# walk2: extra TensorE matmuls in the second edge walk's per-batch step, using the turned one-hot tiles and the upper half of the node-spread PSUM banks

A Trainium2 kernel in raw Bass, reviewed for correctness before it was run.

## The reference

~~~python
import numpy as np
import jax
import jax.numpy as jnp
def _softmax(x, axis=-1):
    return jax.nn.softmax(x, axis=axis)
def _gelu(x):
    return jax.nn.gelu(x, approximate=True)
def _silu(x):
    return jax.nn.silu(x)
def _sigmoid(x):
    return jax.nn.sigmoid(x)
def _layernorm(x, axis=-1, eps=1e-05):
    m = jnp.mean(x, axis=axis, keepdims=True)
    v = jnp.var(x, axis=axis, keepdims=True)
    return (x - m) / jnp.sqrt(v + eps)
def _scatter_add(tgt, idx, src, axis=0):
    return tgt.at[idx].add(src)
def _segment_sum(src, seg, n):
    return jax.ops.segment_sum(src, seg, n)
kernel_name = 'mk_gps_d1_gnn_r8_5834b6'
def setup_inputs(seed: int=0):
    np.random.seed(seed)
    _w = jnp.asarray
    def _rec_inputs():
        import jax
        import jax.numpy as jnp
        _gk = jax.random.key(seed)
        x = -0.0001074 + 0.9999 * jax.random.normal(jax.random.fold_in(_gk, 1), (6250, 256), jnp.float32)
        _s = jax.random.randint(jax.random.fold_in(_gk, 2), (50000,), 0, 6250, jnp.int32)
        _d = jax.random.randint(jax.random.fold_in(_gk, 3), (50000,), 0, 6250, jnp.int32)
        _loop = jnp.arange(6250, dtype=jnp.int32)
        src = jnp.concatenate([_s, _d, _loop])
        dst = jnp.concatenate([_d, _s, _loop])
        _o = jnp.argsort(dst, stable=True)
        src = src[_o]
        dst = dst[_o]
        return (x, src, dst)
    x, src, dst = _rec_inputs()
    def _L0_gnn_setup():
        import jax, jax.numpy as jnp
        import numpy as np
        N_ENT = 6250
        N_EDGE = 62500
        D = 256
        H1, C1 = (8, 64)
        NEG_SLOPE = 0.2
        LN_EPS = 1e-05
        def _gat_conv(x, edge_index, W, att_src, att_dst, bias, heads, out_ch, concat):
            n = x.shape[0]
            loops = jnp.arange(n)
            src = jnp.concatenate([edge_index[0], loops])
            dst = jnp.concatenate([edge_index[1], loops])
            h = (x @ W).reshape(n, heads, out_ch)
            a_src = jnp.sum(h * att_src[None], axis=-1)
            a_dst = jnp.sum(h * att_dst[None], axis=-1)
            e = jax.nn.leaky_relu(a_src[src] + a_dst[dst], NEG_SLOPE)
            m = jax.lax.stop_gradient(jax.ops.segment_max(e, dst, num_segments=n))
            p = jnp.exp(e - m[dst])
            denom = jax.ops.segment_sum(p, dst, num_segments=n)
            alpha = p / denom[dst]
            out = jax.ops.segment_sum(h[src] * alpha[..., None], dst, num_segments=n)
            out = out.reshape(n, heads * out_ch) if concat else out.mean(axis=1)
            return out + bias
        key = jax.random.key(seed)
        ks = jax.random.split(key, 12)
        s = 0.05
        return {'edge_index': jax.random.randint(ks[0], (2, N_EDGE), 0, N_ENT), 'x': jax.random.normal(ks[1], (N_ENT, D), dtype=jnp.float32), 'ln_w': jnp.ones((D,), jnp.float32), 'ln_b': jnp.zeros((D,), jnp.float32), 'W1': jax.random.normal(ks[2], (D, H1 * C1), dtype=jnp.float32) * s, 'att_src1': jax.random.normal(ks[3], (H1, C1), dtype=jnp.float32) * s, 'att_dst1': jax.random.normal(ks[4], (H1, C1), dtype=jnp.float32) * s, 'b1': jnp.zeros((H1 * C1,), jnp.float32), 'W2': jax.random.normal(ks[5], (H1 * C1, D), dtype=jnp.float32) * s, 'att_src2': jax.random.normal(ks[6], (1, D), dtype=jnp.float32) * s, 'att_dst2': jax.random.normal(ks[7], (1, D), dtype=jnp.float32) * s, 'b2': jnp.zeros((D,), jnp.float32)}
    _L0_gnn_all = _L0_gnn_setup()
    _L0_gnn_in = {k: v for k, v in _L0_gnn_all.items() if k in ('ln_w', 'ln_b', 'W1', 'att_src1', 'att_dst1', 'b1', 'W2', 'att_src2', 'att_dst2', 'b2')}
    del _L0_gnn_all
    def _L0_mix_setup():
        import jax, jax.numpy as jnp
        import numpy as np
        DIM = 256
        HEADS = 4
        DIM_HEAD = 32
        NUM_MEM = 4
        HIDDEN = HEADS * DIM_HEAD
        SCALE = DIM_HEAD ** (-0.5)
        def rmsnorm(x, g):
            n = jnp.linalg.norm(x, axis=-1, keepdims=True)
            return x / jnp.maximum(n, 1e-12) * g * x.shape[-1] ** 0.5
        key = jax.random.key(seed)
        ks = jax.random.split(key, 8)
        B, N = (4, 2048)
        return {'x': jax.random.normal(ks[0], (B, N, DIM), jnp.float32), 't': jax.random.normal(ks[1], (B,), jnp.float32), 'w_qkv': jax.random.normal(ks[2], (DIM, 3 * HIDDEN), jnp.float32) * 0.02, 'mem_kv': jax.random.normal(ks[3], (2, HEADS, DIM_HEAD, NUM_MEM), jnp.float32), 'w_out': jax.random.normal(ks[4], (HIDDEN, DIM), jnp.float32) * 0.02, 'b_out': jnp.zeros((DIM,), jnp.float32), 'g_out': jnp.ones((DIM,), jnp.float32), 'g_pre': jnp.ones((DIM,), jnp.float32)}
    _L0_mix_all = _L0_mix_setup()
    _L0_mix_in = {k: v for k, v in _L0_mix_all.items() if k in ('t', 'w_qkv', 'mem_kv', 'w_out', 'b_out', 'g_out', 'g_pre')}
    del _L0_mix_all
    def _L0_ffn_setup():
        import math
        import jax, jax.numpy as jnp
        import numpy as np
        CAPACITY_FACTOR = 1.25
        key = jax.random.key(seed)
        ks = jax.random.split(key, 5)
        B, L, D, F, E = (8, 1024, 256, 1024, 8)
        h = jax.random.normal(ks[0], (B, L, D), dtype=jnp.float32)
        gate_w = jax.random.normal(ks[1], (D, E), dtype=jnp.float32) * 0.02
        gate_b = jnp.zeros((E,), dtype=jnp.float32)
        w1 = jax.random.normal(ks[2], (E, D, F), dtype=jnp.float32) * (1.0 / math.sqrt(D))
        b1 = jnp.zeros((E, F), dtype=jnp.float32)
        w2 = jax.random.normal(ks[3], (E, F, D), dtype=jnp.float32) * (1.0 / math.sqrt(F))
        b2 = jnp.zeros((E, D), dtype=jnp.float32)
        return {'h': h, 'gate_w': gate_w, 'gate_b': gate_b, 'w1': w1, 'b1': b1, 'w2': w2, 'b2': b2}
    _L0_ffn_all = _L0_ffn_setup()
    _L0_ffn_in = {k: v for k, v in _L0_ffn_all.items() if k in ('gate_w', 'gate_b', 'w1', 'b1', 'w2', 'b2')}
    del _L0_ffn_all
    return {'x': x, 'src': src, 'dst': dst, 'L0_gnn_ln_w': _L0_gnn_in['ln_w'], 'L0_gnn_ln_b': _L0_gnn_in['ln_b'], 'L0_gnn_W1': _L0_gnn_in['W1'], 'L0_gnn_att_src1': _L0_gnn_in['att_src1'], 'L0_gnn_att_dst1': _L0_gnn_in['att_dst1'], 'L0_gnn_b1': _L0_gnn_in['b1'], 'L0_gnn_W2': _L0_gnn_in['W2'], 'L0_gnn_att_src2': _L0_gnn_in['att_src2'], 'L0_gnn_att_dst2': _L0_gnn_in['att_dst2'], 'L0_gnn_b2': _L0_gnn_in['b2'], 'L0_mix_t': _L0_mix_in['t'], 'L0_mix_w_qkv': _L0_mix_in['w_qkv'], 'L0_mix_mem_kv': _L0_mix_in['mem_kv'], 'L0_mix_w_out': _L0_mix_in['w_out'], 'L0_mix_b_out': _L0_mix_in['b_out'], 'L0_mix_g_out': _L0_mix_in['g_out'], 'L0_mix_g_pre': _L0_mix_in['g_pre'], 'L0_ffn_gate_w': _L0_ffn_in['gate_w'], 'L0_ffn_gate_b': _L0_ffn_in['gate_b'], 'L0_ffn_w1': _L0_ffn_in['w1'], 'L0_ffn_b1': _L0_ffn_in['b1'], 'L0_ffn_w2': _L0_ffn_in['w2'], 'L0_ffn_b2': _L0_ffn_in['b2']}
def reference(x, src, dst, L0_gnn_ln_w, L0_gnn_ln_b, L0_gnn_W1, L0_gnn_att_src1, L0_gnn_att_dst1, L0_gnn_b1, L0_gnn_W2, L0_gnn_att_src2, L0_gnn_att_dst2, L0_gnn_b2, L0_mix_t, L0_mix_w_qkv, L0_mix_mem_kv, L0_mix_w_out, L0_mix_b_out, L0_mix_g_out, L0_mix_g_pre, L0_ffn_gate_w, L0_ffn_gate_b, L0_ffn_w1, L0_ffn_b1, L0_ffn_w2, L0_ffn_b2):
    import jax
    import jax.numpy as jnp
    def _L0_gnn_ref(edge_index, x, ln_w, ln_b, W1, att_src1, att_dst1, b1, W2, att_src2, att_dst2, b2):
        import jax, jax.numpy as jnp
        import numpy as np
        N_ENT = 6250
        N_EDGE = 62500
        D = 256
        H1, C1 = (8, 64)
        NEG_SLOPE = 0.2
        LN_EPS = 1e-05
        def _gat_conv(x, edge_index, W, att_src, att_dst, bias, heads, out_ch, concat):
            n = x.shape[0]
            loops = jnp.arange(n)
            src = jnp.concatenate([edge_index[0], loops])
            dst = jnp.concatenate([edge_index[1], loops])
            h = (x @ W).reshape(n, heads, out_ch)
            a_src = jnp.sum(h * att_src[None], axis=-1)
            a_dst = jnp.sum(h * att_dst[None], axis=-1)
            e = jax.nn.leaky_relu(a_src[src] + a_dst[dst], NEG_SLOPE)
            m = jax.lax.stop_gradient(jax.ops.segment_max(e, dst, num_segments=n))
            p = jnp.exp(e - m[dst])
            denom = jax.ops.segment_sum(p, dst, num_segments=n)
            alpha = p / denom[dst]
            out = jax.ops.segment_sum(h[src] * alpha[..., None], dst, num_segments=n)
            out = out.reshape(n, heads * out_ch) if concat else out.mean(axis=1)
            return out + bias
        mu = jnp.mean(x, axis=-1, keepdims=True)
        var = jnp.var(x, axis=-1, keepdims=True)
        h = (x - mu) / jnp.sqrt(var + LN_EPS) * ln_w + ln_b
        h = jax.nn.elu(_gat_conv(h, edge_index, W1, att_src1, att_dst1, b1, H1, C1, True))
        return _gat_conv(h, edge_index, W2, att_src2, att_dst2, b2, 1, D, False)
    def _L0_mix_ref(x, t, w_qkv, mem_kv, w_out, b_out, g_out, g_pre):
        import jax, jax.numpy as jnp
        import numpy as np
        DIM = 256
        HEADS = 4
        DIM_HEAD = 32
        NUM_MEM = 4
        HIDDEN = HEADS * DIM_HEAD
        SCALE = DIM_HEAD ** (-0.5)
        def rmsnorm(x, g):
            n = jnp.linalg.norm(x, axis=-1, keepdims=True)
            return x / jnp.maximum(n, 1e-12) * g * x.shape[-1] ** 0.5
        b, n, c = x.shape
        xn = rmsnorm(x, g_pre)
        qkv = xn @ w_qkv
        q, k, v = jnp.split(qkv, 3, axis=-1)
        def to_heads(z):
            return z.reshape(b, n, HEADS, DIM_HEAD).transpose(0, 2, 3, 1)
        q, k, v = map(to_heads, (q, k, v))
        mk = jnp.broadcast_to(mem_kv[0], (b, HEADS, DIM_HEAD, NUM_MEM))
        mv = jnp.broadcast_to(mem_kv[1], (b, HEADS, DIM_HEAD, NUM_MEM))
        k = jnp.concatenate([mk, k], axis=-1)
        v = jnp.concatenate([mv, v], axis=-1)
        q = jax.nn.softmax(q, axis=-2) * SCALE
        k = jax.nn.softmax(k, axis=-1)
        context = jnp.einsum('bhdn,bhen->bhde', k, v)
        out = jnp.einsum('bhde,bhdn->bhen', context, q)
        out = out.transpose(0, 3, 1, 2).reshape(b, n, HIDDEN)
        out = rmsnorm(out @ w_out + b_out, g_out)
        return out + x
    def _L0_ffn_ref(h, gate_w, gate_b, w1, b1, w2, b2):
        import math
        import jax, jax.numpy as jnp
        import numpy as np
        CAPACITY_FACTOR = 1.25
        B, L, D = h.shape
        E = gate_w.shape[1]
        T = B * L
        C = max(1, math.ceil(CAPACITY_FACTOR * T / E))
        x = h.reshape(T, D)
        logits = x @ gate_w + gate_b
        probs = jax.nn.softmax(logits, axis=-1)
        idx = jnp.argmax(probs, axis=-1)
        prb = jnp.take_along_axis(probs, idx[:, None], axis=1)[:, 0]
        one_hot = jax.nn.one_hot(idx, E, dtype=jnp.float32)
        pos = (jnp.cumsum(one_hot, axis=0) * one_hot).sum(-1).astype(jnp.int32) - 1
        kept = pos < C
        pos_safe = jnp.where(kept, pos, C)
        buf = jnp.zeros((E, C, D), dtype=h.dtype).at[idx, pos_safe].set(x, mode='drop')
        hmid = jax.nn.relu(jnp.einsum('ecd,edf->ecf', buf, w1) + b1[:, None, :])
        ybuf = jnp.einsum('ecf,efd->ecd', hmid, w2) + b2[:, None, :]
        pos_g = jnp.minimum(pos, C - 1)
        y_tok = ybuf[idx, pos_g] * (prb * kept)[:, None]
        y = y_tok.reshape(B, L, D)
        y = jnp.nan_to_num(y, nan=0.0, posinf=10000.0, neginf=-10000.0)
        return y
    edge_index = jnp.stack([src, dst])
    xn = _layernorm(x, axis=-1)
    x = x + _L0_gnn_ref(edge_index, xn, L0_gnn_ln_w, L0_gnn_ln_b, L0_gnn_W1, L0_gnn_att_src1, L0_gnn_att_dst1, L0_gnn_b1, L0_gnn_W2, L0_gnn_att_src2, L0_gnn_att_dst2, L0_gnn_b2) + _L0_mix_ref(xn[None], L0_mix_t, L0_mix_w_qkv, L0_mix_mem_kv, L0_mix_w_out, L0_mix_b_out, L0_mix_g_out, L0_mix_g_pre)[0]
    x = x + _L0_ffn_ref(_layernorm(x, axis=-1)[None], L0_ffn_gate_w, L0_ffn_gate_b, L0_ffn_w1, L0_ffn_b1, L0_ffn_w2, L0_ffn_b2)[0]
    return x
_drawn_inputs = setup_inputs
def setup_inputs(seed=0):
    import zlib
    import numpy as np
    out = dict(_drawn_inputs(seed))
    spreads = {'L0_gnn_ln_w': (1.0, 0.6),
     'L0_gnn_ln_b': (0.0, 0.1),
     'L0_gnn_b1': (0.0, 0.1),
     'L0_gnn_b2': (0.0, 0.1),
     'L0_mix_b_out': (0.0, 0.1),
     'L0_mix_g_out': (1.0, 0.2),
     'L0_mix_g_pre': (1.0, 0.6),
     'L0_ffn_gate_b': (0.0, 0.1),
     'L0_ffn_b1': (0.0, 0.8),
     'L0_ffn_b2': (0.0, 0.8)}
    factors = {'L0_gnn_att_src1': 3.736,
     'L0_gnn_att_dst1': 8.0,
     'L0_gnn_att_src2': 8.0,
     'L0_gnn_att_dst2': 8.0,
     'L0_mix_w_qkv': 8.0,
     'L0_mix_mem_kv': 8.0,
     'L0_mix_w_out': 8.0}
    for name, (base, spread) in spreads.items():
        noise = np.random.default_rng([zlib.crc32(name.encode()), seed]).standard_normal(out[name].shape)
        drawn = base * np.exp(spread * noise) if base else spread * noise
        out[name] = jnp.asarray(drawn.astype(out[name].dtype))
    for name, factor in factors.items():
        out[name] = (out[name] * factor).astype(out[name].dtype)
    return out
~~~

## The kernel before

This version passed the check below.

Parts that the change does not touch are left out, as marked.

~~~python
from contextlib import ExitStack
import math
import concourse.bass as bass
from concourse import mybir
F32 = mybir.dt.float32
I32 = mybir.dt.int32
BF16 = mybir.dt.bfloat16
ALU = mybir.AluOpType
ACT = mybir.ActivationFunctionType
X = mybir.AxisListType.X
RMAX = bass.bass_isa.ReduceOp.max
IndexOn = bass.IndirectOffsetOnAxis
P = 128
N, D = 6250, 256
TILES = -(-N // P)
NP = TILES * P
LAST = N - (TILES - 1) * P
E = 106250
GROUP = 2 * P
GROUPS = -(-E // GROUP)
CROSS = TILES - 1
STEPS = GROUPS + CROSS
SLOTS = 2 * GROUPS + CROSS
KT = 4
PG = GROUPS // KT
VPB = CROSS // KT
PAIRED, ALONE = PG // 2, VPB // 4
BLOCK = PAIRED + ALONE
SEAT = PAIRED // 2
HALF_SLOTS, HALF_STEPS = 4 * SEAT + VPB, 2 * SEAT + VPB
# ... lines 31 to 33 left out
HALF = 4 * C1 + 4
ROW1 = 2 * HALF
ROW2 = D + 2
SLOPE = 0.2
EPS = 1e-5
SPREAD = 60.0
BIG = 2.0 ** 100
MH, MD, MEM = 4, 32, 4
QK = MH * MD
KCH = -(-N // 512)
EXPERTS, FF = 8, 1024
CAP = -(-5 * N // (4 * EXPERTS))
CT = -(-CAP // P)
ROWX = 2 * D + 4
AT_W, AT_ID, AT_R, AT_NM = 2 * D, 2 * D + 1, 2 * D + 2, 2 * D + 3
REC = ROWX - D
NOBODY = float(1 << 20)
# ... lines 51 to 136 left out
def gps_program(nc, x, src, dst, ln_w, ln_b, W1, att_s1, att_d1, b1, W2, att_s2, att_d2, b2,
# ... lines 138 to 140 left out
    with root:
        def dram(name, shape):
            return nc.dram_tensor(name, shape, F32).ap()
# ... lines 144 to 152 left out
        def allocator(stack):
            def sb(name, shape, dt=F32):
                return stack.enter_context(nc.sbuf_tensor(name, shape, dt))
            def sem(name):
                taken.append(nc.alloc_semaphore(name=name))
# ... lines 158 to 160 left out
        PS = root.enter_context(nc.psum_tensor("PS", [P, 8, 512], F32))
# ... lines 162 to 166 left out
        SRC = sb("SRC", [P, SLOTS + VPB], I32)
        DST = sb("DST", [P, SLOTS + VPB])
        TK = sb("TK", [1, STEPS], I32)
# ... lines 170 to 172 left out
        with ExitStack() as mid:
# ... lines 174 to 178 left out
            ADM = sb1("ADM1", [P, TILES, 2 * H1])
            SELF = sb1("SELF1", [P, TILES, H1])
            ACC = sb1("ACC1", [P, TILES, ROW1])
# ... lines 182 to 191 left out
        with ExitStack() as tokens:
            sbt, _ = allocator(tokens)
            XR = sbt("XR", [P, TILES, ROWX])
# ... lines 195 to 197 left out
            with ExitStack() as mid:
                sb2, _ = allocator(mid)
                ADM = sb2("ADM2", [P, TILES, 2])
                SELF = sb2("SELF2", [P, TILES, 1])
                ACC = sb2("ACC2", [P, TILES, D + 1])
# ... lines 203 to 206 left out
                XB = flat[:, 0:size].rearrange("p (u j n) -> p u j n", u=2, j=CT)
                XN = flat[:, size:size + 2 * CT * D].rearrange("p (u j n) -> p u j n", u=2, j=CT)
# ... lines 209 to 211 left out
PIECES = (4, 6, 11, 12, 16)
SCALAR_OWN, FIRST_OWN = 12, 3
def front(nc, allocator, dev, ACC):
# ... lines 215 to 217 left out
    FROM = [sum(PIECES[:p]) for p in range(len(PIECES) + 1)]
    whole = TILES - 1
    with ExitStack() as st:
        sb, sem = allocator(st)
        xt = ACC[:, :, :].rearrange("p t c -> p (t c)")[:, TILES * (ROW1 - D):].rearrange("p (t d) -> p t d", d=D)
        Y = sb("Y", [P, 4, D])
        YT = sb("YT", [P, 4, 2, P])
        WA = sb("WA", [P, 2, ROW1 + 16])
# ... lines 226 to 240 left out
        SE, DE = sb("SE", [PG, KT, GROUP], I32), sb("DE", [PG, KT, GROUP], I32)
        SF, DF = sb("SF", [PG, KT, GROUP]), sb("DF", [PG, KT, GROUP])
        SEV, DEV = sb("SEV", [CROSS, P], I32), sb("DEV", [CROSS, P], I32)
        SFV, DFV = sb("SFV", [CROSS, P]), sb("DFV", [CROSS, P])
# ... lines 245 to 285 left out
        def _(pool):
# ... lines 287 to 292 left out
            pool.iota(iota_row[:, :], [[1, P]], base=0, channel_multiplier=0,
                      allow_small_or_imprecise_dtypes=True).then_inc(consts, 1)
            pool.iota(lane[:, :], [[0, 1]], base=0, channel_multiplier=1,
                      allow_small_or_imprecise_dtypes=True).then_inc(consts, 1)
            pool.wait_ge(slots_ready, 1)
            for part, table in ((SEV, src), (DEV, dst)):
# ... lines 299 to 343 left out
        def _(pe):
# ... lines 345 to 376 left out
            for t in range(TILES):
# ... lines 378 to 383 left out
                if t == 6:
                    pe.wait_ge(tiles_ready, 1)
                    pe.matmul(PS[:, 6, :], ones[0:1, :], tile_f[:, 0:512], start=True, stop=True)
                    pe.matmul(PS[:, 7, 0:2 * GROUPS - 512], ones[0:1, :], tile_f[:, 512:], start=True, stop=True).then_inc(tiles_spread, 1)
                if t == 34:
                    pe.wait_ge(edges_float, 1)
# ... lines 390 to 395 left out
            pe.wait_ge(ext_most, 1)
            pe.matmul(PS[:, 7, 0:2 * H1], extc[:, 0:1].to_broadcast([2 * H1, P]), ident[0:2 * H1, 0:2 * H1], start=True, stop=True)
        @block.vector
        def _(dve):
# ... lines 400 to 508 left out
            def extremes(j, a, b):
                dve.wait_ge(rows_ready, b)
                by_head = AD1[:, a:b, 0:H1].rearrange("p t h -> p h t")
                dve.tensor_reduce(ext[:, j, 0:H1], by_head, X, ALU.max)
                return dve.tensor_reduce(ext[:, j, H1:], by_head, X, ALU.min, negate=True)
            def some(t, first, per, p):
                a = FROM[p] + per * (t - first)
# ... lines 516 to 571 left out
def walk(nc, allocator, dev, layer, table, AD, ADM, SELF, ACC, arena=None):
    PS, ident, iota_row, ones, SRC, DST, TK = (dev[k] for k in (
        "PS", "ident", "iota_row", "ones", "SRC", "DST", "TK"))
    H, W = layer.heads, layer.wide
    tag = f"w{H}_"
    B = 4
    NB = SLOTS // B
    RING = 6
    assert SLOTS % B == 0
    with ExitStack() as st:
        sb, sem = allocator(st)
        place = sb if arena is None else carver(arena)
        G = place(tag + "G", [P, RING, B, layer.row])
        idx = sb(tag + "idx", [P, RING, B], I32)
        S = place(tag + "S", [P, RING, B, P])
        ident16 = sb(tag + "ident16", [P, P], BF16)
        ST = sb(tag + "ST", [P, 2, B, P], BF16)
        parts = sb(tag + "parts", [P, 3, TILES, 2 * H], BF16)
        rest = sb(tag + "rest", [P, TILES, 2 * H])
        Z = sb(tag + "Z", [P, 2, B, H])
        PW = sb(tag + "PW", [P, RING, B, H])
        SW = None if H > 1 else place(tag + "SW", [P, 2, B, P])
# ... lines 594 to 610 left out
        MX = sb("x" + tag + "MX", [P, TILES, H])
        XZ = sb("x" + tag + "Zb", [P, TILES, H])
# ... lines 613 to 617 left out
        XG = place("x" + tag + "Gx", [P, layer.row])
        xidx = sb("x" + tag + "idx", [P, 1], I32)
        XS = place("x" + tag + "Sx", [P, P])
# ... lines 621 to 660 left out
        def _(act):
            def stage(n, r):
                act.activation(idx[:, r, :], SRC[:, bass.ds(n * B, B)], ACT.Copy).then_inc(staged, 1)
            def copy_turned(n, r):
                act.wait_ge(turned, n + 1)
                if not isinstance(n, int) or n > 1:
                    act.wait_ge(spread, n - 1)
                act.activation(ST[:, r % 2, :, :], PS[:, 4 + r % 2, :].bitcast(BF16)[:, 0:B * P].rearrange("p (b q) -> p b q", b=B), ACT.Copy).then_inc(st_ready, 1)
            def weigh(n, r):
                act.wait_ge(z_ready, n + 1)
# ... lines 671 to 728 left out
        def _(pe):
# ... lines 730 to 738 left out
            def spread_nodes(b_, t=None):
# ... lines 740 to 745 left out
                for (_, j, slots), at in zip(steps_of(b_), t):
                    for b in slots:
                        for i in range(3):
                            last = pe.matmul(PS[:, 6 + r % 2, b * 2 * H:(b + 1) * 2 * H], ST[:, r % 2, b, :],
                                             parts[:, i, bass.ds(at, 1), :].rearrange("p a b -> p (a b)"), start=i == 0, stop=i == 2)
                last.then_inc(spread, 1)
# ... lines 752 to 777 left out
            with pe.If(pe.value_load(wide[0:1, 0:1], min_val=0, max_val=1) > 0):
                for s, _ in tiles(pe, 0, SLOTS, 1):
                    pe.wait_ge(cols, s + 1)
                    for h in range(H):
                        o = PS[:, h // 4, (h % 4) * P:(h % 4 + 1) * P]
                        pe.matmul(o, ones[:, :], diag[:, h, :], start=True, stop=False)
                        last = pe.matmul(o, off[:, :], ident[:, :], start=False, stop=True)
                    last.then_inc(spread_out, 1)
            pe.wait_ge(ident_ready, 1)
# ... lines 787 to 799 left out
        def _(dve):
# ... lines 801 to 849 left out
            def scale_own(a, b):
                for t in range(a, b):
                    feat = ACC[:, t, :].rearrange("p (a c) -> p a c", a=2)[:, :, 0:4 * C1].rearrange("p a (h c) -> p a h c", h=4)
                    weight = SELF[:, t, :].rearrange("p (a h) -> p a h", a=2)
                    dve.tensor_tensor(feat, feat, one(weight, 3, C1), ALU.mult).then_inc(own_scaled, 1)
            def step(b, hots=True, more=True):
                n, r, q = b.n, b.slot(RING), b.round(RING)
                scale(n + 1, (r + 1) % RING, 0)
# ... lines 858 to 941 left out
MIX = {"prepare": (2, 0, 1, 3), "keys": (5, TILES, 1, 5), "context": (59, 2 * (TILES // 4), 1, 5), "fold": (88, 0, 1, 5),
# ... lines 943 to 956 left out
def walk2(nc, allocator, dev, table, AD, ADM, SELF, ACC, XR, rings):
# ... lines 958 to 960 left out
    W = D + 1
    B = 4
    NB = SLOTS // B
    RING = 6
    HOT = 3
    PAIRS = MIX["context"][1] + 1
    assert SLOTS % B == 0
    with ExitStack() as st:
        sb, sem = allocator(st)
        place = carver(rings)
        G = place("w1_G", [P, RING, B, ROW2])
        SW = place("w1_SW", [P, 2, B, P])
        S = place("w1_S", [P, HOT, B, P // 2]).bitcast(BF16)
        HS = place("w1_HS", [P, 2, ROW2])
        idx = sb("w1_idx", [P, RING, B], I32)
        ident16 = sb("w1_ident16", [P, P], BF16)
        ST = sb("w1_ST", [P, 2, B, P], BF16)
        parts = sb("w1_parts", [P, 3, TILES, 2], BF16)
        rest = sb("w1_rest", [P, TILES, 2])
        Z = sb("w1_Z", [P, 2, B, 1])
        PW = sb("w1_PW", [P, RING, B, 1])
# ... lines 982 to 988 left out
        MX, XZ = sb("xw1_MX", [P, TILES, 1]), sb("xw1_Zb", [P, TILES, 1])
# ... lines 990 to 993 left out
        XG = early("xw1_Gx", [P, ROW2])
# ... lines 995 to 998 left out
        HALFWAY = TILES - 20
        blank = early("blank", [P, REC])
        XA = early("XA", [P, 6, D])
        YA = early("YA", [P, 2, D])
        YTA = early("YTA", [P, 2, 2, P])
        KE = early("KE", [P, N + MEM])
        V = early("V", [P, TILES, QK])
        KX = early("KX", [P, 2, 2 * P])
        EK = early("EK", [P, 2, 2, P])
        WR = early("WR", [P, 2, 3 * QK])
        WKV = early("WKV", [P, 2, 2 * QK])
        WO = early("WO", [P, D])
# ... lines 1011 to 1014 left out
        YC = sb("YC", [P, D])
        YT = sb("YTC", [P, 2, P])
        WQ = sb("WQ", [P, 2, QK])
        q = sb("q", [P, 2, QK])
        QT = sb("QT", [P, P])
# ... lines 1020 to 1105 left out
        def _(act):
            def stage(n, r):
                act.activation(idx[:, r, :], SRC[:, bass.ds(n * B, B)], ACT.Copy).then_inc(staged, 1)
            def copy_turned(n, r):
                act.wait_ge(turned, n + 1)
                if not isinstance(n, int) or n > 1:
                    act.wait_ge(spread, n - 1)
                act.activation(ST[:, r % 2, :, :], PS[:, 4 + r % 2, :].bitcast(BF16)[:, 0:B * P].rearrange("p (b q) -> p b q", b=B), ACT.Copy).then_inc(st_ready, 1)
            def weigh(n, r):
                act.wait_ge(z_ready, n + 1)
# ... lines 1116 to 1130 left out
                            act.wait_ge(a_kv, t.n - 1)
                        act.activation(YTA[:, t.slot(2), :, :], PS[:, 1, 0:2 * P].rearrange("p (k q) -> p k q", k=2), ACT.Copy).then_inc(a_yt, 1)
                def keep(t):
                    if t.among(TILES):
                        rows = LAST if t.fixed and t.base == TILES - 1 else P
                        act.wait_ge(a_kv, t.n + 1)
                        act.activation(KE[:, bass.ds(t.n * P, rows)], PS[:, 3, QK:QK + rows], ACT.Copy)
                        act.activation(V[0:rows, bass.ds(t.n, 1), :].rearrange("p a b -> p (a b)"), PS[0:rows, 3, 0:QK], ACT.Copy).then_inc(a_copied, 1)
                copy(a.back(2))
                keep(a.back(4))
                normal(a)
            def context(a):
                def exps(g):
                    if g.among(PAIRS):
                        w = LAST + MEM if g.fixed and g.base == PAIRS - 1 else 2 * P
                        if g.fixed and g.base == 0:
                            act.wait_ge(keys_max, 1)
                        if not g.fixed or g.base > 1:
                            act.wait_ge(b_turned, g.n - 1)
                        act.sem_inc(act_passed, 1)
                        act.activation(KX[:, g.slot(2), 0:w], KE[:, bass.ds(g.n * 2 * P, w)], ACT.Exp, bias=nkm[:, :],
                                       accum_out=kg[:, bass.ds(g.n, 1)]).then_inc(b_exp, 1)
                def copy(g):
                    if g.among(PAIRS):
                        rows, j = (LAST + MEM, 1) if g.fixed and g.base == PAIRS - 1 else (P, 2)
                        act.wait_ge(b_turned, g.n + 1)
                        if not g.fixed or g.base > 1:
                            act.wait_ge(b_used, g.n - 1)
                        act.activation(EK[0:rows, g.slot(2), 0:j, :], PS[0:rows, 1, 0:j * P].rearrange("p (j c) -> p j c", j=j), ACT.Copy).then_inc(b_ek, 1)
                copy(a.back(2))
                exps(a)
            def queries(a, phase):
                def normal(t):
                    if t.among(TILES):
                        if t.fixed and t.base <= 10:
                            for c in range(7) if t.base == 10 else (t.base // 7,):
                                act.wait_ge(xc_in[c], 32 if c == 6 else 16)
                        if not t.fixed or t.base > 0:
                            act.wait_ge(c_turned, t.n)
                        act.sem_inc(act_passed, 1)
                        act.activation(YC[:, :], raw(t.n), ACT.Identity, bias=column(nmu, t.n), scale=column(unit, t.n)).then_inc(c_y, 1)
                def copy(t):
                    if t.among(TILES):
                        act.wait_ge(c_turned, t.n + 1)
                        if not t.fixed or t.base > 0:
                            act.wait_ge(c_q, t.n)
                        act.activation(YT[:, :, :], PS[:, 1, 0:2 * P].rearrange("p (k q) -> p k q", k=2), ACT.Copy).then_inc(c_yt, 1)
                def exps(t):
                    if t.among(TILES):
                        act.wait_ge(c_max, t.n + 1)
                        s = t.slot(2)
                        for h in range(MH):
                            last = act.activation(q[:, s, h * MD:(h + 1) * MD], PS[:, 3, h * MD:(h + 1) * MD], ACT.Exp,
                                                  bias=nqm[:, s, h:h + 1], accum_out=qs[:, s, h:h + 1])
                        last.then_inc(c_exp, 1)
                def copy_q(t):
                    if t.among(TILES):
                        act.wait_ge(c_qturned, t.n + 1)
                        if not t.fixed or t.base > 0:
                            act.wait_ge(c_o, t.n)
                        act.activation(QT[:, :], PS[:, 1, 2 * P:3 * P], ACT.Copy).then_inc(c_qt, 1)
                def keep(t):
                    if t.among(TILES):
                        act.wait_ge(c_o, t.n + 1)
                        act.activation(skip(t.n), PS[:, 3, 2 * P:2 * P + D], ACT.Copy)
                        act.activation(PS[:, 3, 2 * P:2 * P + D], PS[:, 3, 2 * P:2 * P + D], ACT.Square, accum_out=column(ss, t.n)).then_inc(c_ot, 1)
                def root(t):
                    if t.base % 6 == 0 and t.among(TILES):
                        w = min(6, TILES - t.base) if t.fixed else 6
                        act.wait_ge(c_ot, t.n + w)
                        act.sem_inc(act_passed, 1)
                        act.activation(ss[:, bass.ds(t.n, w)], ss[:, bass.ds(t.n, w)], ACT.Sqrt).then_inc(c_root, 1)
                if phase == 0:
                    normal(a)
                    copy(a.back(1))
                    copy_q(a.back(4))
                    exps(a.back(2))
                    keep(a.back(5))
                else:
                    root(a.back(10))
            for n in range(RING):
                stage(n, n)
            for at in range(HALFWAY, TILES, 4):
                some = range(at, min(at + 4, TILES))
                act.activation(ACC[:, some[0]:some[-1] + 1, :], ones[:, 0:1].unsqueeze(1).to_broadcast([P, len(some), W]),
                               ACT.Copy, scale=0.0).then_inc(zeroed, 1)
            act.wait_ge(flag_ready, 1)
            with act.If(act.value_load(wide[0:1, 0:1], min_val=0, max_val=1) > 0):
                act.activation(xidx[:, :], SRC[:, 0:1], ACT.Copy).then_inc(xstaged, 1)
                for s, _ in tiles(act, 1, SLOTS, 1):
                    act.wait_ge(xfetched, 16 * s)
                    act.activation(xidx[:, :], SRC[:, bass.ds(s, 1)], ACT.Copy).then_inc(xstaged, 1)
            act.wait_ge(xz_ready, 1)
            act.activation(SELF[:, :, :], XZ[:, :, :], ACT.Exp).then_inc(self_ready, 1)
            copy_turned(0, 0)
            copy_turned(1, 1)
            weigh(0, 0)
            copy_turned(2, 2)
            weigh(1, 1)
            def step(n, r):
                weigh(n + 2, (r + 2) % RING)
                copy_turned(n + 3, (r + 3) % RING)
            for b, mixing, a, phase in schedule(act, 0, NB - RING):
                n, r = b.n, b.slot(RING)
                act.wait_ge(fetched[r], b.round(RING) * (16 * B) + 16 * B)
                stage(n + RING, r)
                if mixing == "keys":
                    keys(a)
                elif mixing == "context":
                    context(a)
                step(n, r)
                if mixing == "queries":
                    queries(a, phase)
            for n in range(NB - RING, NB - 3):
                step(n, n % RING)
            weigh(NB - 1, (NB - 1) % RING)
        @block.tensor
        def _(pe):
            def turn(n, r, h):
                pe.wait_ge(hot, n + 1)
                if not isinstance(n, int) or n > 1:
                    pe.wait_ge(st_ready, n - 1)
                out = PS[:, 4 + r % 2, :].bitcast(BF16)
                for b in range(B):
                    last = pe.transpose(out[:, b * P:(b + 1) * P], S[:, h, b, :], ident16[:, :])
                last.then_inc(turned, 1)
            def spread_nodes(b_, t=None):
                n, r = b_.n, b_.slot(RING)
                t = tiles_of(pe, b_) if t is None else t
                pe.wait_ge(st_ready, n + 1)
                if not isinstance(n, int) or n > 1:
                    pe.wait_ge(z_ready, n - 1)
                for (_, j, slots), at in zip(steps_of(b_), t):
                    for b in slots:
                        for i in range(3):
                            last = pe.matmul(PS[:, 6 + r % 2, b * 2:(b + 1) * 2], ST[:, r % 2, b, :],
                                             parts[:, i, bass.ds(at, 1), :].rearrange("p a b -> p (a b)"), start=i == 0, stop=i == 2)
                last.then_inc(spread, 1)
            def sum_up(n, r, k, j, slots):
                pe.wait_ge(scaled, 2 * n + slots[0] // 2 + 1)
                if not isinstance(n, int) or k > 1:
                    pe.wait_ge(merged, k)
                for b in slots:
                    last = pe.matmul(PS[:, 2 * j, 0:W], SW[:, r % 2, b, :], G[:, r, b, 1:1 + W], start=b == slots[0], stop=b == slots[-1])
                last.then_inc(summed, 1)
            def step(b, mixing=None, a=None):
                n, r, h = b.n, b.slot(RING), b.slot(HOT)
                t, mine = tiles_of(pe, b.back(-2)), steps_of(b)
                for step_ in mine[:len(mine) // 2]:
                    sum_up(n, r, *step_)
                spread_nodes(b.back(-2), t)
                turn(n + 3, (r + 3) % RING, (h + 3) % HOT)
                if mixing == "keys":
                    if a.fixed and a.base == 3:
                        pe.wait_ge(prepared, 2)
                    keys(a)
                elif mixing == "context":
                    context(a)
                for step_ in mine[len(mine) // 2:]:
                    sum_up(n, r, *step_)
            def keys(a):
                def turn_y(t):
                    if t.among(TILES):
                        pe.wait_ge(a_y, t.n + 1)
                        if not t.fixed or t.base > 0:
                            pe.wait_ge(a_yt, t.n)
                        for k in range(2):
                            last = pe.transpose(PS[:, 1, k * P:(k + 1) * P], YA[:, t.slot(2), k * P:(k + 1) * P], ident[:, :])
                        last.then_inc(a_turned, 1)
                def product(t):
                    if t.among(TILES):
                        pe.wait_ge(a_yt, t.n + 1)
                        if not t.fixed or t.base > 0:
                            pe.wait_ge(a_copied, t.n)
                        for k in range(2):
                            pe.matmul(PS[:, 3, 0:QK], YTA[:, t.slot(2), k, :], WKV[:, k, QK:2 * QK], start=k == 0, stop=k == 1)
                        for k in range(2):
                            last = pe.matmul(PS[:, 3, QK:2 * QK], WKV[:, k, 0:QK], YTA[:, t.slot(2), k, :], start=k == 0, stop=k == 1)
                        last.then_inc(a_kv, 1)
                turn_y(a.back(1))
                product(a.back(3))
            def context(a):
                def turn_k(g):
                    if g.among(PAIRS):
                        pe.wait_ge(b_exp, g.n + 1)
                        if not g.fixed or g.base > 0:
                            pe.wait_ge(b_ek, g.n)
                        if g.fixed and g.base == PAIRS - 1:
                            last = pe.transpose(PS[0:LAST + MEM, 1, 0:P], KX[:, g.slot(2), 0:LAST + MEM], ident[:, :])
                        else:
                            for j in range(2):
                                last = pe.transpose(PS[:, 1, j * P:(j + 1) * P], KX[:, g.slot(2), j * P:(j + 1) * P], ident[:, :])
                        last.then_inc(b_turned, 1)
                def product(g):
                    if g.among(PAIRS):
                        pe.wait_ge(b_ek, g.n + 1)
                        if g.fixed and g.base == PAIRS - 1:
                            last = pe.matmul(PS[:, 3, 0:P], EK[0:LAST + MEM, g.slot(2), 0, :], V[0:LAST + MEM, TILES - 1, :], start=False, stop=True)
                        else:
                            for j in range(2):
                                last = pe.matmul(PS[:, 3, 0:P], EK[:, g.slot(2), j, :],
                                                 V[:, bass.ds(g.n * 2 + j, 1), :].rearrange("p a b -> p (a b)"),
                                                 start=g.fixed and g.base == 0 and j == 0, stop=False)
                        last.then_inc(b_used, 1)
                turn_k(a.back(1))
                product(a.back(3))
            def fold(m):
                if m == 1:
                    pe.wait_ge(k_ctx, 1)
                    pe.transpose(PS[:, 1, 0:P], ctx[:, :], ident[:, :]).then_inc(k_turned, 1)
                if m == 3:
                    pe.wait_ge(k_ctx, 2)
                    pe.matmul(PS[:, 3, 0:D], ctxT[:, :], WO[:, :], start=True, stop=True).then_inc(k_done, 1)
            def queries(a, phase):
                def turn_q(t):
                    if t.among(TILES):
                        pe.wait_ge(c_qn, t.n + 1)
                        pe.wait_ge(c_yt, min(t.n + 3, TILES) if t.fixed else t.n + 3)
                        if not t.fixed or t.base > 0:
                            pe.wait_ge(c_qt, t.n)
                        pe.transpose(PS[:, 1, 2 * P:3 * P], q[:, t.slot(2), :], ident[:, :]).then_inc(c_qturned, 1)
                def turn_y(t):
                    if t.among(TILES):
                        pe.wait_ge(c_y, t.n + 1)
                        if not t.fixed or t.base > 0:
                            pe.wait_ge(c_yt, t.n)
                        if not t.fixed or t.base > 3:
                            pe.wait_ge(c_qt, t.n - 3)
                        for k in range(2):
                            last = pe.transpose(PS[:, 1, k * P:(k + 1) * P], YC[:, k * P:(k + 1) * P], ident[:, :])
                        last.then_inc(c_turned, 1)
                def product_o(t):
                    if t.among(TILES):
                        pe.wait_ge(c_qt, t.n + 1)
                        pe.wait_ge(c_exp, min(t.n + 3, TILES) if t.fixed else t.n + 3)
                        if not t.fixed or t.base > 0:
                            pe.wait_ge(c_ot, t.n)
                        pe.matmul(PS[:, 3, 2 * P:2 * P + D], QT[:, :], CW[:, :], start=True, stop=True).then_inc(c_o, 1)
                def product_q(t):
                    if t.among(TILES):
                        if t.fixed and t.base == 0:
                            pe.wait_ge(cw_ready, 1)
                        pe.wait_ge(c_yt, t.n + 1)
                        if not t.fixed or t.base > 0:
                            pe.wait_ge(c_exp, t.n)
                        if not t.fixed or t.base > 3:
                            pe.wait_ge(c_ot, t.n - 3)
                        for k in range(2):
                            last = pe.matmul(PS[:, 3, 0:QK], YT[:, k, :], WQ[:, k, :], start=k == 0, stop=k == 1)
                        last.then_inc(c_q, 1)
                if phase == 1:
                    turn_q(a.back(3))
                    turn_y(a)
                    product_o(a.back(4))
                    product_q(a.back(1))
            pe.wait_ge(ext_ready, 1)
            pe.transpose(PS[0:2, 6, 0:P], ext[:, :], ident[:, :]).then_inc(ext_turned, 1)
            pe.wait_ge(ext_most, 1)
            pe.matmul(PS[:, 7, 0:2], extc[:, 0:1].to_broadcast([2, P]), ident[0:2, 0:2], start=True, stop=True).then_inc(ext_all, 1)
            pe.wait_ge(flag_ready, 1)
            with pe.If(pe.value_load(wide[0:1, 0:1], min_val=0, max_val=1) > 0):
                for s, _ in tiles(pe, 0, SLOTS, 1):
                    pe.wait_ge(cols, s + 1)
                    pe.matmul(PS[:, 0, 0:P], ones[:, :], diag[:, :], start=True, stop=False)
                    pe.matmul(PS[:, 0, 0:P], off[:, :], ident[:, :], start=False, stop=True).then_inc(spread_out, 1)
            pe.wait_ge(ident_ready, 1)
            turn(0, 0, 0)
            turn(1, 1, 1)
            pe.wait_ge(parts_ready, 1)
            spread_nodes(At(None, RING, 0))
            turn(2, 2, 2)
            spread_nodes(At(None, RING, 1))
            step(At(None, RING, 0))
            for b, mixing, a, phase in schedule(pe, 1, NB - 3):
                step(b, mixing, a)
                if mixing == "fold":
                    fold(a.base)
                elif mixing == "queries":
                    queries(a, phase)
            spread_nodes(At(None, RING, NB - 1))
            for n in range(NB - 3, NB):
                for step_ in steps_of(n):
                    sum_up(n, n % RING, *step_)
        @block.vector
        def _(dve):
            mix_ = Chain(dve, mix_own)
            def one_hot(n, h, slots=range(B)):
                for b in slots:
                    last = dve.tensor_scalar(S[:, h, b, :], iota_row[:, :], DST[:, bass.ds(n * B + b, 1)], None, ALU.is_equal)
                if B - 1 in slots:
                    last.then_inc(hot, 1)
            def logits(n, r, rounds, between=lambda b: None):
                dve.wait_ge(spread, n + 1)
                dve.wait_ge(fetched[r], rounds * (16 * B) + 16 * B)
                node = PS[:, 6 + r % 2, 0:B * 2].rearrange("p (b c) -> p b c", b=B)
                z = Z[:, r % 2, :, :]
                dve.tensor_tensor(z, G[:, r, :, 0:1], node[:, :, 0:1], ALU.add).then_inc(own, 1)
# ... lines 1428 to 1443 left out
            def merge(k, j):
# ... lines 1445 to 1448 left out
                dve.tensor_tensor(acc, acc, PS[:, 2 * j, 0:W], ALU.add).then_inc(merged, 1)
            def step(b, hots=True, more=True):
                n, r = b.n, b.slot(RING)
                scale(n + 1, (r + 1) % RING, 0)
# ... lines 1453 to 1489 left out
            def keys(a, b):
                add_mine(a.back(2), b)
                t = a.back(5)
                if t.among(TILES):
# ... lines 1494 to 1496 left out
                    if t.fixed and t.base == TILES - 1:
                        mix_.link(last)
                        dve.tensor_reduce(nkm[:, :], kmx[:, :], X, ALU.max, negate=True).then_inc(keys_max, 1)
            def fold(m):
                if m == 0:
# ... lines 1502 to 1512 left out
            def queries(a, phase):
                def largest(t):
                    if t.among(TILES):
                        dve.wait_ge(c_q, t.n + 1)
                        dve.tensor_reduce(nqm[:, t.slot(2), :], PS[:, 3, 0:QK].rearrange("p (h d) -> p h d", h=MH), X, ALU.max,
                                          negate=True).then_inc(c_max, 1)
                def share(t):
                    if t.among(TILES):
# ... lines 1521 to 1551 left out
            dve.tensor_reduce(ext[:, 0:1], by_head, X, ALU.max)
            dve.tensor_reduce(ext[:, 1:2], by_head, X, ALU.min, negate=True).then_inc(ext_ready, 1)
            dve.sem_inc(merged, 1)
            dve.tensor_copy(ident16[:, :], ident[:, :]).then_inc(ident_ready, 1)
# ... lines 1556 to 1631 left out
def between(nc, allocator, dev, ACC, AD2):
    PS, ident, table1, table2 = (dev[k] for k in ("PS", "ident", "table1", "table2"))
    W2A, b1c, b1m = (dev[k] for k in ("W2A", "b1c", "b1m"))
    FT = F1 // P
    FIRST = [0] + list(range(1, TILES + 1, 4))
    GR = len(FIRST) - 1
    BANKS = 6
    assert FIRST[-1] == TILES
    with ExitStack() as st:
        sb, sem = allocator(st)
        RD = sb("RD", [P, TILES, H1])
        EX = sb("EX", [P, 4, 4 * P])
        ELT = sb("ELT", [P, 2, FT, 4 * P])
# ... lines 1645 to 1774 left out
PARTS = (4, 5, 8, 14, 10, 8)
AHEAD, LEAD, ROOT = 3, 3, 2
def deliver(nc, allocator, dev, ACC, XR, weights_in, XB, first_in):
    PS, ident, ones, iota_row, xbuf, out = (dev[k] for k in ("PS", "ident", "ones", "iota_row", "xbuf", "out"))
    AT = [sum(PARTS[:g]) for g in range(len(PARTS) + 1)]
    LASTG = len(PARTS) - 1
    NOWHERE = float(1 << 20)
    assert AT[-1] == TILES
    with ExitStack() as st:
        sb, sem = allocator(st)
        RD = dev["rstd"]
# ... lines 1786 to 1791 left out
        XT = sb("XT1", [P, 4, 2, P])
        lmax, first, psum_, place, full = (sb(n, [P, TILES]) for n in ("lmax", "first", "psum_", "place", "full"))
        spare = carver(dev["SRC"][:, :].bitcast(F32))
        EXL, CU = spare("EXL", [P, TILES, EXPERTS]), spare("CU", [P, TILES, EXPERTS])
        LG = dev["DST"][:, 6 * TILES:(6 + EXPERTS) * TILES].rearrange("p (t e) -> p t e", e=EXPERTS)
        OH = sb("OH", [P, TILES, EXPERTS], BF16)
        BASE = sb("BASE", [P, len(PARTS), EXPERTS], BF16)
        MORE = sb("MORE", [P, EXPERTS])
# ... lines 1800 to 1820 left out
        def _(pool):
            pool.memset(ones16[:, :], 1.0).then_inc(consts, 1)
            pool.affine_select(out=tri[:, :], in_=ones[:, :], compare_op=ALU.is_gt, fill=0.0,
                               base=0, pattern=[[1, P]], channel_multiplier=-1).then_inc(consts, 1)
            pool.iota(lane[:, :], [[0, 1]], base=0, channel_multiplier=1, allow_small_or_imprecise_dtypes=True).then_inc(consts, 1)
            pool.iota(order[:, :], [[-1, EXPERTS]], base=EXPERTS, channel_multiplier=0, allow_small_or_imprecise_dtypes=True).then_inc(consts, 1)
            pool.iota(XR[:, :, AT_ID], [[P, TILES]], base=0, channel_multiplier=1, allow_small_or_imprecise_dtypes=True).then_inc(record, 1)
            pool.wait_ge(record, 1)
            for g in range(len(PARTS)):
# ... lines 1830 to 1946 left out
        def _(pe):
# ... lines 1948 to 1960 left out
            def count(g):
                a, b, w = AT[g], AT[g + 1], PARTS[g]
                pe.wait_ge(hot, g + 1)
                place_ = PS[:, 4 + g % 2, 0:w * EXPERTS]
                pe.matmul(place_, tri[:, :], OH[:, a:b, :].rearrange("p t e -> p (t e)"), start=True, stop=False)
                pe.matmul(place_.rearrange("p (t e) -> p t e", e=EXPERTS), ones16[:, :], one(BASE[:, g, :], 1, w), start=False, stop=False)
                for i in range(w - 1):
# ... lines 1968 to 1985 left out
def experts(nc, allocator, dev, weights_in, XB, XN, first_in):
    PS, ident, xbuf, out = (dev[k] for k in ("PS", "ident", "xbuf", "out"))
    w1, w2, c1, c2 = (dev[k] for k in ("w1", "w2", "c1", "c2"))
    KF = FF // P
    CH = [(0, 512), (512, CAP - 512)]
    REST = CAP - (CT - 1) * P
    with ExitStack() as st:
        sb, sem = allocator(st)
        XT = sb("XT", [P, 2, CT * P])
        HT = sb("HT", [P, KF, CAP])
        who = sb("who", [P, 2, CT], I32)
        Y = sb("Ye", [P, 4, D])
        CW = sb("CWe", [P, 4, D])
        CL = sb("CL", [P, 2, D])
        YX = sb("YX", [P, 2, D])
        number = sb("numb", [P, 2, D], I32)
        finite = sb("fini", [P, 2, D], I32)
        O = sb("Oe", [P, 4, D])
# ... lines 2004 to 2011 left out
        PER = 4
# ... lines 2013 to 2075 left out
        def _(act):
            def norm(u, j):
                act.activation(XN[:, u, j, :], XB[:, u, j, 0:D], ACT.Identity, bias=XB[:, u, j, AT_NM - D:AT_NM - D + 1],
                               scale=XB[:, u, j, AT_R - D:AT_R - D + 1]).then_inc(normed, 1)
            def expert(e, u, more=True):
                act.wait_ge(weights_in[u], (e - u) * 32 + 64)
                if isinstance(e, int) and e == 0:
# ... lines 2083 to 2171 left out
INS = ["x", "src", "dst", "L0_gnn_ln_w", "L0_gnn_ln_b", "L0_gnn_W1", "L0_gnn_att_src1", "L0_gnn_att_dst1",
# ... lines 2173 to 2185 left out
def kernel(**inputs):
# ... lines 2187 to 2191 left out
    args = [nc.dram_tensor(n, a.shape, mybir.dt.from_np(a.dtype), kind="ExternalInput").ap() for n, a in arrays.items()]
    out = nc.dram_tensor("out", [N, D], F32, kind="ExternalOutput").ap()
# ... lines 2194 to 2197 left out
~~~

## The change

The second walk issues short bursts of TensorE work separated by waits on VectorE and ScalarE, so the array tends to fall back to its slower clock. The change adds six bf16 matmuls per batch, placed between the node spread and the next transposes, to keep the array active. Their operands are the transposed one-hots already in `ST`. Their results go to columns 256 to 511 of banks 6 and 7, which no other code in the walk reads, so the output should not change.

~~~diff
--- before.py
+++ after.py
@@ -1272,14 +1272,18 @@
                     pe.wait_ge(merged, k)
                 for b in slots:
                     last = pe.matmul(PS[:, 2 * j, 0:W], SW[:, r % 2, b, :], G[:, r, b, 1:1 + W], start=b == slots[0], stop=b == slots[-1])
                 last.then_inc(summed, 1)
+            def busy(r):
+                for i in range(6):
+                    pe.matmul(PS[:, 6 + r % 2, 256:512], ST[:, r % 2, i % B, :], ST[:, r % 2, 0:2, :].rearrange("p b e -> p (b e)"), start=True, stop=True)
             def step(b, mixing=None, a=None):
                 n, r, h = b.n, b.slot(RING), b.slot(HOT)
                 t, mine = tiles_of(pe, b.back(-2)), steps_of(b)
                 for step_ in mine[:len(mine) // 2]:
                     sum_up(n, r, *step_)
                 spread_nodes(b.back(-2), t)
+                busy(r)
                 turn(n + 3, (r + 3) % RING, (h + 3) % HOT)
                 if mixing == "keys":
                     if a.fixed and a.base == 3:
                         pe.wait_ge(prepared, 2)
~~~

## The check

The check is the build for the chip, then a run in the instruction-level simulator with its race detector on. The run must end, and the outputs must be finite and agree with the reference within bounds. The ways it can end:

A. it passes
B. a data race: two accesses to the same memory (SBUF, PSUM or DRAM) that nothing orders, a PSUM bank conflict among them
C. a semaphore race: a wait that different increments can meet, or an increment or clear that is not ordered with a wait and can change what the wait sees
D. deadlock or hang: instructions wait on each other for ever, whether the build finds the cycle, the simulator stops, or the run times out
E. NaN or inf turns up in an output or on the way
F. wrong values: finite, but they differ from the reference by more than the check allows
G. a read of memory that was never written or still holds another tile's data, or an access out of bounds
H. the build refuses the kernel: no space, an operand or instruction that the hardware rules do not allow, or a check of the builder such as low-precision accumulation
I. the chip stops the program with an error

## The review, before the run

**Shapes and dtypes.** `ST[:, r % 2, i % B, :]` is a [128,128] bf16 stationary operand. `ST[:, r % 2, 0:2, :]` flattens to [128,256]. The output is 256 fp32 columns, ending exactly at the bank's 512. Safe.

**Uninitialised reads.** In step n, `spread_nodes(b.back(-2))` has waited `st_ready >= n+3`. That covers the copy into `ST[:, (n+2)%2]`, and `(n+2)%2 == r%2`. `copy_turned` fills all `B*P` columns, so the operands are written and finite.

**Reuse of `ST`.** The next writer of that half is `copy_turned(n+4)`, which waits `spread >= n+3`. That count is reached before `busy(n)`, so by itself it is not enough. It also waits `turned >= n+5`, raised by `turn(n+4)` in PE step n+1, after `busy(n)` in PE order. The last case is n = NB-5 with `turn(NB-1)` in step NB-4, and it holds as well. Safe.

**Semaphores.** `busy` adds no wait and no increment, so the counts of `spread`, `turned`, `summed` and `z_ready` are unchanged. No new cycle and no semaphore race.

**Accumulation bits.** Each `start=True` clears bits, not data, over the whole bank. The spread groups in columns 0:8 are already closed with `stop=i == 2`, and the next spread begins with `start=True`. The dummy groups are single matmuls. Values are not disturbed by this route.

**Earlier readers of banks 6 and 7.** Before writing bank `6 + (n+2)%2`, `spread_nodes(n+2)` waits `z_ready >= n+1`. The logits of batch n have therefore finished with that bank before `busy(n)`. Safe.

**The next reader of the same bank.** This place deserves the least trust. With n = 10, r = 4:

- `spread_nodes(12)` writes `PS[:, 6, 0:8]`, and its last matmul raises `spread` to 13.
- `busy(4)` then writes `PS[:, 6, 256:512]` six times, on all 128 partitions.
- VectorE's `logits(12)` does `dve.wait_ge(spread, 13)`, then reads `PS[:, 6, 0:8]` in `dve.tensor_tensor(z, G[:, r, :, 0:1], node[:, :, 0:1], ALU.add)`.

The `spread` increment comes before the dummy matmuls, so it says nothing about their completion. The other wait in `logits` before that read is `fetched[r]`, a DMA count. PE does not wait for `z_ready >= 13` until `spread_nodes(14)` in step 12, two steps later. The visible waits therefore order neither access before the other.

The columns are disjoint, but the bank is the same. The Trainium skill's PSUM page states that a TensorE write and a VectorE read of one bank and quadrant collide even on disjoint columns, and that the hardware reports this instead of stalling. The window is wide. Six matmuls of 256 columns take about 6 × 109 ns, or 0.65 µs, at the warm clock and twice that cold. VectorE is released at the start of this window.

The existing code guards by bank elsewhere. `product_o` writes `PS[:, 3, 2*P:2*P+D]` yet waits `c_exp`, which concerns columns 0:128 of bank 3. `turn_q` waits `c_yt` for the other columns of bank 1. `busy` has no such guard.

One thing could save it. If the hidden part of VectorE's `step` merges the second half of batch n before calling `logits(n+2)`, the `summed` wait would cover `busy(n)`, because those sums follow it on PE. PE places the spread between the two halves, and ScalarE needs `z_ready` early for `weigh(n+2)`. That suggests the logits run before the second merge, so this escape is unlikely.

**Build limits.** Output is fp32 PSUM, operands are bf16 SBUF, and no allocation is added. Nothing to refuse.

Chances: A 0.13, B 0.82, C 0.01, D 0.01, E 0.005, F 0.005, G 0.005, H 0.005, I 0.01.

Forecast: B

## The result

The version failed with a data race.

~~~text
PsumBankConflict: PSUM bank conflict (core 0): DVE READ(PS) and the earlier PE WRITE(PS) both use PSUM bank 6, partitions 0-31, and nothing orders them: the earlier instruction is PE instruction #6047 and engine DVE is only synchronized with PE instructions through #6041. Two engines may not access one 2048-byte PSUM bank within the same 32-partition quadrant at the same time, reads included and whether or not their bytes overlap (here partitions 0-127 on PE and 0-127 on DVE): the bank is one single-ported RAM per partition and the hardware does not arbitrate. On trn2 the NEFF runs to completion and NRT reports TRAINIUM_NC_ERROR_TYPE_PSUM_COLLISION (NRT_EXEC_COMPLETED_WITH_ERR, code 1004), a colliding read can return corrupted data and a colliding Activation or DVE write is mostly dropped; measured for every pairing of a PE write, an Activation read or write and a DVE read or write in one block, clean across quadrants and across banks. Order the two with a semaphore wait, or put them on different banks. (neuron-cc's scheduler fences such pairs, in a pass concourse does not run; Tile serializes the accesses to each PSUM bank.)
Prior Instruction I-26075 :  PE Matmult out=[dt.float32@PS_set+3328:[[4096, 128], [1, 256]]] in=[dt.bfloat16@w1_ST_set:[[1024, 128], [1, 256]], dt.bfloat16@w1_ST_set+128:[[1024, 128], [1, 128]]] start_tensor_calc=True stop_tensor_calc=True tile_size=(128, 128) tile_position=(0, 0) 
Current Instruction I-43064 : DVE TensorTensor wait:S[w1_fetched2]>=64 out=[dt.float32@w1_Z_set:[[8, 128], [1, 4]]] in=[dt.float32@weights_set+2064:[[8720, 128], [258, 4]], dt.float32@PS_set+3072:[[4096, 128], [2, 4]]] op=AluOpType.add  update:S[w1_logit_own]++1
~~~

## The repair

A later version passed the same check. Against the failing version:

~~~diff
--- before.py
+++ after.py
@@ -1269,19 +1269,19 @@
             def sum_up(n, r, k, j, slots):
                 pe.wait_ge(scaled, 2 * n + slots[0] // 2 + 1)
                 if not isinstance(n, int) or k > 1:
                     pe.wait_ge(merged, k)
                 for b in slots:
                     last = pe.matmul(PS[:, 2 * j, 0:W], SW[:, r % 2, b, :], G[:, r, b, 1:1 + W], start=b == slots[0], stop=b == slots[-1])
                 last.then_inc(summed, 1)
             def busy(r):
                 for i in range(6):
-                    pe.matmul(PS[:, 6 + r % 2, 256:512], ST[:, r % 2, i % B, :], ST[:, r % 2, 0:2, :].rearrange("p b e -> p (b e)"), start=True, stop=True)
+                    pe.matmul(PS[:, 4 + r % 2, 256:512], ST[:, r % 2, i % B, :], ST[:, r % 2, 0:2, :].rearrange("p b e -> p (b e)"), start=True, stop=True)
             def step(b, mixing=None, a=None):
                 n, r, h = b.n, b.slot(RING), b.slot(HOT)
                 t, mine = tiles_of(pe, b.back(-2)), steps_of(b)
                 for step_ in mine[:len(mine) // 2]:
                     sum_up(n, r, *step_)
                 spread_nodes(b.back(-2), t)
                 busy(r)
                 turn(n + 3, (r + 3) % RING, (h + 3) % HOT)
                 if mixing == "keys":
~~~

## Why

**The fault.** `busy(r)` writes `PS[:, 6 + r % 2, 256:512]`, the bank that `spread_nodes(b.back(-2), t)` has just filled in columns 0:8. The increment that releases VectorE to read that bank is `last.then_inc(spread, 1)`, on the last matmul of the spread. The six new matmuls follow it on TensorE and carry no increment.

VectorE's `logits` waits `dve.wait_ge(spread, n + 1)` and a DMA count, then reads `PS[:, 6 + r % 2, 0:B * 2]`. Neither wait covers the new matmuls.

**The trip in the message.** The reading instruction waits `S[w1_fetched2]>=64`, so its ring slot is 2 and its round 0. Its `G` offset, 2064 = 2 × 4 × 258, is also slot 2. This is `logits` of batch 2.

It reads `PS_set+3072`, and 3072 = 6 × 512 is the start of bank 6. The writer's output at `PS_set+3328` is column 256 of the same bank, 256 columns wide, which is the output of `busy`.

Batch 2 is spread in step 0, `step(At(None, RING, 0))`, so the writer is `busy(0)`. Its stationary operand starts at `w1_ST_set+128`, so `i % B` is 1 and `i` is 1 or 5. VectorE is synchronized through PE instruction #6041, and the writer is #6047, six later. That fits #6041 as the spread's last matmul, #6042 to #6047 as the six dummy matmuls, and `i` = 5.

The order is therefore:

1. TensorE spreads batch 2 into bank 6 and raises `spread` to 3.
2. VectorE may now read bank 6.
3. TensorE writes columns 256:512 of bank 6 six times.

Nothing orders steps 2 and 3. The columns are disjoint, but the check works by bank and 32-partition quadrant. TensorE next waits on VectorE for this bank in `spread_nodes(4)`, with `pe.wait_ge(z_ready, n - 1)`, in step 2. That is too late.

**The repair.** One line changes: the output moves to `PS[:, 4 + r % 2, 256:512]`. Operands, count, position and semaphores stay the same. The transposes fill `B * P` = 512 bf16 of each of these banks, which is fp32 columns 0:256, so the dummy output is again disjoint in columns. What matters is that the bank's reader is ordered on both sides.

- **The reader before.** `copy_turned(n+2)` reads bank 4 + n % 2 and then raises `st_ready` to n+3. `spread_nodes(n+2)` waits for that value before `busy(n)` runs.
- **The reader after.** For n up to NB-5 the next printed read of that bank is `copy_turned(n+4)`, which waits `turned >= n+5`; after the last step, n = NB-4, the printed walk has no further read of it. `turn(n+4)` raises it in step n+1, after `busy(n)` on TensorE, whose matmuls complete in program order.
- **The reader in between.** `turn(n+3)` in step n and `copy_turned(n+3)` use the other bank of the pair.

This is a cure and not a silencing: the existing increments now enclose the extra writes. In the printed batch steps, banks 6 and 7 return to the spread and the logits. The operands in `ST` were already safe and play no part.

**What is not settled.** The identity of #6041 is inferred from the count of six. `steps_of` and part of VectorE's code are left out, so that nothing else uses banks 4 and 5 in this phase rests on the passing run. Putting the `spread` increment on the last dummy matmul would also order the read, at the price of delaying the logits; not run. No run shown measures whether the extra matmuls make the walk faster.

## On a chip

Yes, when the two accesses overlap in time: by the Trainium skill's PSUM page and the tool message, a TensorE write and a VectorE read of one bank and quadrant raise a collision error (status 1004) even on disjoint columns. The read can return wrong data, which here would enter the attention logits.

## The review in hindsight

The review named the fault and the right letter. The deciding step was to ask what the releasing increment covers: "The `spread` increment comes before the dummy matmuls, so it says nothing about their completion." It then compared banks rather than columns and looked for TensorE's next wait on `z_ready` for that bank, which comes two steps later.

The one escape it left open was a second merge before the logits, which depended on lines left out; the message closed it, with VectorE synchronized only through #6041. The review worked the case at batch 12, while the run stopped at batch 2, the first step; the structure is the same. There is no real flaw. Its account of `ST` reuse, by way of `turned >= n+5`, is the same ordering that holds back the later reader of banks 4 and 5 in the repair.

## What to carry to other kernels

When instructions are added after one that carries a semaphore increment, check whether the engine released by that increment touches the same PSUM bank, whatever the columns. Unused columns of a bank are not free space: TensorE and VectorE or ScalarE must be ordered per bank and 32-partition quadrant. For filler matmuls, check among other things that the bank's previous access by another engine has already been waited for, that its next one is released by a later TensorE increment, and that no accumulation group is open in the bank, since a `start=True` matmul clears the written-bits of the whole bank in the quadrants it writes.
